# Language-conditioned adapter norm, shared feed-forward and top-1 routed experts

A Trainium2 kernel in raw Bass, and a series of changes to it. Each change is traced through the code, then its result is given.

The kernel takes eight batches of 128 tokens in two groups. It applies an adapter chosen by language, normalizes and scales the result, and picks one expert per token. The five engines run separate instruction streams that only semaphores order, and the eight PSUM banks are used again and again for transposes, router numbers, shared feed-forward and expert tiles. The gpsimd queue scatters the scaled tokens with their row numbers into `slots_x`, and the sync queue reads them back in the ranges of `PIECES`. `r_rows`, the shared feed-forward plus the input, is written to `out`, and the expert rows `y` are then scattered onto it with an add. Overflow tiles past the first `RARE` run only inside a branch.

## The inputs

The reference program's inputs, by name, type and shape:

~~~text
x: float32 [8, 128, 128]
itok_B_0_8: int32 [8]
L0_cond_W1: float32 [10, 128, 32]
L0_cond_b1: float32 [10, 32]
L0_cond_W2: float32 [10, 32, 128]
L0_cond_b2: float32 [10, 128]
L0_cond_gamma: float32 [10, 128]
L0_cond_beta: float32 [10, 128]
L0_ffn_router_w: float32 [8, 128]
L0_ffn_expert_gate: float32 [8, 128, 256]
L0_ffn_expert_up: float32 [8, 128, 256]
L0_ffn_expert_down: float32 [8, 256, 128]
L0_ffn_shared_gate: float32 [128, 256]
L0_ffn_shared_up: float32 [128, 256]
L0_ffn_shared_down: float32 [256, 128]
~~~

## The kernel

This version passes the check below. Parts that the changes do not touch are left out, as marked.

~~~python
from contextlib import ExitStack
import concourse.bass as bass
from concourse import mybir
from concourse.alu_op_type import AluOpType as ALU
P = 128
F32 = mybir.dt.float32
BF16 = mybir.dt.bfloat16
I32 = mybir.dt.int32
U32 = mybir.dt.uint32
ACT = mybir.ActivationFunctionType
AX_X = mybir.AxisListType.X
LN_EPS = 1e-5
def adaln_moe_kernel(nc, x, ids, w1rw, w2b2, lang_vecs, shared_w, expert_w, out):
    S, B, H = x.shape
    A1, L, _ = w2b2.shape
    A = A1 - 1
    E = expert_w.shape[1]
    K2 = 2
    FF = K2 * P
    T = B * S
    assert S == P and H == P and shared_w.shape[1] == 2 * FF + K2 * H
    GROUPS = 2
    GB = B // GROUPS
    OVER = (T - P) // P
    TILES = E + OVER
    RARE = 4
    FIRST, KEPT, USED = 0, E, 2 * E
    AGAIN = 2 * E + 1
    ALL = AGAIN + E
    COUNT = ALL + 1
    ROW = H + 1
    NO_TOKEN = 4 * T
    slots_x = nc.dram_tensor("slots_x", (TILES * P, ROW), F32, kind="Internal").ap()
    out_rows = out.rearrange("b s h -> (b s) h")
    with ExitStack() as ctx:
        def sb(name, shape, dt=F32):
            return ctx.enter_context(nc.sbuf_tensor(name, shape, dt))
        def sem(name):
            return ctx.enter_context(nc.semaphore(name))
        bank = [ctx.enter_context(nc.psum_tensor(f"bank{i}", [P, 512], F32)) for i in range(8)]
        ident = sb("ident", [P, P])
        tri = sb("tri", [P, P], BF16)
        ones = sb("ones", [P, P], BF16)
# ... lines 44 to 99 left out
        own = sb("own", [1, OVER])
        over_ex_f = sb("over_ex_f", [1, OVER])
        over_size = sb("over_size", [1, 1], I32)
        over_ex = sb("over_ex", [1, OVER], I32)
        x_rows = sb("x_rows", [P, B, ROW])
        sg = sb("sg", [P, 2, 512])
        hs = sb("hs", [P, K2, T])
        r_rows = sb("r_rows", [P, B, H])
        slot_x = sb("slot_x", [P, TILES, ROW])
        exT = sb("exT", [P, 2, P])
        eg = sb("eg", [P, 2, FF])
        eh = sb("eh", [P, 3, FF])
        ehT = sb("ehT", [P, 2, K2, P])
        y = sb("y", [P, TILES, H])
        x_in = [sem(f"x_in{i}") for i in range(GROUPS)]
        ids_in, vec_in, w1_in, w2_in = sem("ids_in"), sem("vec_in"), sem("w1_in"), sem("w2_in")
        sh_in, ex_in = sem("sh_in"), sem("ex_in")
        pool_const, dve_const, warm_set = sem("pool_const"), sem("dve_const"), sem("warm_set")
        lang_hot_done, params_ps, params_done = sem("lang_hot_done"), sem("params_ps"), sem("params_done")
# ... lines 119 to 124 left out
        logits_ps, top_done, tanh_done, score_done = sem("logits_ps"), sem("top_done"), sem("tanh_done"), sem("score_done")
        is_top_done, ranked_done, first_done, hot_done = sem("is_top_done"), sem("ranked_done"), sem("first_done"), sem("hot_done")
        score_pool = sem("score_pool")
        count_ps, over_n_done, pos_ps, shift_ps = sem("count_ps"), sem("over_n_done"), sem("pos_ps"), sem("shift_ps")
        home_hot_done, place_hot_done, at_home_done = sem("home_hot_done"), sem("place_hot_done"), sem("at_home_done")
        table_done, near_done, at_near_done = sem("table_done"), sem("near_done"), sem("at_near_done")
        beyond_done, far_done, at_last_done, slot_done = sem("beyond_done"), sem("far_done"), sem("at_last_done"), sem("slot_done")
        starts_step, over_ex_done = sem("starts_step"), sem("over_ex_done")
        n_ps, scaled = sem("n_ps"), sem("scaled")
        fill_x, x_out, r_out = sem("fill_x"), sem("x_out"), sem("r_out")
        sg_ps, su_ps, sg_done, hs_done = sem("sg_ps"), sem("su_ps"), sem("sg_done"), sem("hs_done")
        sd_ps, r_done = sem("sd_ps"), sem("r_done")
        PIECES = [*((E + i, E + i + 1) for i in range(RARE)), *((i, i + 2) for i in range(0, E, 2)), (E + RARE, TILES)]
        slot_x_in = [sem(f"slot_x_in{i}") for i in range(len(PIECES))]
        class Run:
            def __init__(self, name, tiles):
                self.tiles = tiles
                self.n = len(tiles)
                self.over = sum(t >= E for t in tiles)
                self.exT_ps, self.exT_done = sem(f"{name}_exT_ps"), sem(f"{name}_exT_done")
                self.gu_ps, self.eg_done, self.eh_done = sem(f"{name}_gu_ps"), sem(f"{name}_eg_done"), sem(f"{name}_eh_done")
                self.ehT_ps, self.ehT_done = sem(f"{name}_ehT_ps"), sem(f"{name}_ehT_done")
                self.y_ps, self.y_done, self.y_out = sem(f"{name}_y_ps"), sem(f"{name}_y_done"), sem(f"{name}_y_out")
        rare = Run("rare", list(range(E + RARE, TILES)))
        main = Run("main", list(range(E, E + RARE)) + list(range(E)))
        def rare_in_use(engine):
            engine.wait_ge(over_ex_done, 2)
            return engine.value_load(over_size[0:1, 0:1], min_val=0, max_val=P * OVER) > P * RARE
        def piece_of(j):
            return next(i for i, (a, b) in enumerate(PIECES) if a <= j < b)
        WARM, VEC = 4, 5
        N_ROWS, NUM, TABLE = 6, 2, 3
        X_T = (0, 1, 0, 0)
        SH_BANKS = [(0, 1), (7, 5)]
        SH_Y = (4, 6, 2, 7)
        EX_X, EX_GU, EX_H, EX_Y = (2, 5), (0, 1), (4, 7), (3, 6)
        def pair(g, odd):
            return slice(g * GB + odd, (g + 1) * GB, 2)
        PAIRS = (0, 2, 1, 3, 4, 6, 5, 7)
        def pair_no(b):
            return 2 * (b // GB) + b % 2 + 1
        def h_place(b):
            at = (b % GB) // 2
            return bank[6 + b % 2][0:A, at * S:(at + 1) * S]
        def v_place(b):
            at = (b % GB) // 2
            return bank[(2, 3, 4, 5)[2 * (b // GB) + b % 2]][:, at * H:(at + 1) * H]
        def z_place(b):
            return bank[(0, 1, 6, 7, 2, 5, 4, 7)[b]][:, 0:S]
        numbers_ps = bank[NUM][:, 0:GB * E]
        def sh_y_place(b):
            return bank[SH_Y[b % len(SH_Y)]][:, 0:H]
        HT_ACT = (0, 2, 4, 6, 5, 7)
        HT_DVE = (1, 3)
        NT_DVE = (0, 4, 6)
        NT_ACT = (1, 2, 3, 5, 7)
        def relu_done(b):
            return (hT_dve, HT_DVE.index(b) + 1) if b in HT_DVE else (hT_act, HT_ACT.index(b) + 1)
        Z_ORDER = (0, 1, 2, 3, 4, 6, 5, 7)
        def zT_ready(b):
            return zT_ps, Z_ORDER.index(b) + 1
        def z_done(b):
            return (z_act if b % 2 else z_dve, b // 2 + 1)
        def nT_done(b):
            return (nT_dve, NT_DVE.index(b) + 1) if b in NT_DVE else (nT_act, NT_ACT.index(b) + 1)
        def load_numbers(engine, row, n, high):
            values = []
            for i in range(0, n, 4):
                regs = [engine.alloc_register(f"{row.name}_{k}") for k in range(i, min(i + 4, n))]
                engine.reg_load(regs, row[0:1, i:i + len(regs)])
                values += [engine.snap(r, min_val=0, max_val=high) for r in regs]
            return values
        block = ctx.enter_context(nc.Block())
        @block.sync
        def _(sp):
            sp.dma_start(x_tok[:, 0:GB, :], x[:, 0:GB, :]).then_inc(x_in[0], 16)
            sp.dma_start(x_tok[:, GB:B, :], x[:, GB:B, :]).then_inc(x_in[1], 16)
            sp.dma_start(w2_all[:], w2b2).then_inc(w2_in, 16)
            sp.wait_ge(x_in[1], 16)
            sp.dma_start(sh_w[:], shared_w).then_inc(sh_in, 16)
            sp.wait_ge(dve_const, 3)
            sp.dma_start(slots_x.rearrange("(j p) w -> p j w", p=P),
                         empty_row[:].unsqueeze(1).to_broadcast([P, TILES, ROW])).then_inc(fill_x, 16)
            sp.wait_ge(sh_in, 16)
            sp.dma_start(ex_w[:, 0:E // 2, :], expert_w[:, 0:E // 2, :]).then_inc(ex_in, 16)
            sp.dma_start(ex_w[:, E // 2:E, :], expert_w[:, E // 2:E, :]).then_inc(ex_in, 16)
            sp.wait_ge(x_out, 16 * B)
            for i, (a, b) in enumerate(PIECES):
                sp.dma_start(slot_x[:, a:b, :], slots_x[a * P:b * P, :].rearrange("(j p) w -> p j w", p=P)
                             ).then_inc(slot_x_in[i], 16)
            for g in range(GROUPS):
                sp.wait_ge(r_done, (g + 1) * GB)
                sp.dma_start(out[g * GB:(g + 1) * GB].rearrange("b s h -> s b h"), r_rows[:, g * GB:(g + 1) * GB, :]
                             ).then_inc(r_out, 16)
            sp.wait_ge(slot_x_in[-1], 16)
            with sp.If(rare_in_use(sp)):
                sp.wait_ge(rare.y_out, 16 * rare.n)
            sp.wait_ge(main.y_out, 16 * main.n)
        @block.gpsimd
        def _(pool):
            nc.gpsimd.memset(ident[:], 0.0).then_inc(pool_const, 1)
            pool.wait_ge(pool_const, 1)
            nc.gpsimd.affine_select(out=ident[:], in_=ident[:], compare_op=ALU.not_equal, fill=1.0, base=0,
                                    pattern=[[-1, P]], channel_multiplier=1).then_inc(pool_const, 1)
            nc.gpsimd.iota(lang_no[:], [[0, 1]], base=0, channel_multiplier=1,
                           allow_small_or_imprecise_dtypes=True).then_inc(pool_const, 1)
            pool.wait_ge(ids_in, 16)
            lang = load_numbers(nc.gpsimd, ids_sb, B, L - 1)
            pool.wait_ge(w1_in, 16)
            for b in range(0, B, 2):
                nc.gpsimd.tensor_copy(w1_sel[:, b:b + 1, :], w1_all[:, bass.ds(lang[b], 1), :]).then_inc(w1_even, 1)
            nc.gpsimd.memset(tri[:], 1.0).then_inc(pool_const, 1)
            nc.gpsimd.memset(from_first[:, FIRST:E], float(P)).then_inc(pool_const, 1)
            nc.gpsimd.memset(from_first[:, KEPT:KEPT + E], 0.0).then_inc(pool_const, 1)
            nc.gpsimd.memset(from_first[:, USED:USED + 1], float(P)).then_inc(pool_const, 1)
            nc.gpsimd.memset(from_first[:, AGAIN:ALL], -float(P)).then_inc(pool_const, 1)
            nc.gpsimd.memset(from_all[:], float(P)).then_inc(pool_const, 1)
            pool.wait_ge(pool_const, 9)
            nc.gpsimd.affine_select(out=tri[:], in_=tri[:], compare_op=ALU.is_gt, fill=0.0, base=0,
                                    pattern=[[1, P]], channel_multiplier=-1).then_inc(pool_const, 1)
# ... lines 245 to 249 left out
            nc.gpsimd.affine_select(out=from_first[:, AGAIN:ALL], in_=from_first[:, AGAIN:ALL], compare_op=ALU.is_gt,
                                    fill=float(P), base=0, pattern=[[1, E]], channel_multiplier=-1).then_inc(pool_const, 1)
            pool.wait_ge(pool_const, 13)
            nc.gpsimd.affine_select(out=from_first[:, AGAIN:ALL], in_=from_first[:, AGAIN:ALL],
                                    compare_op=ALU.not_equal, fill=0.0, base=0, pattern=[[1, E]],
# ... lines 255 to 267 left out
            nc.gpsimd.iota(steps[:], [[P, OVER]], base=0, channel_multiplier=0,
                           allow_small_or_imprecise_dtypes=True).then_inc(pool_const, 1)
            nc.gpsimd.iota(x_rows[:, :, H].bitcast(I32), [[P, B]], base=0, channel_multiplier=1).then_inc(pool_const, 1)
            pool.wait_ge(tanh_done, 1)
            nc.gpsimd.tensor_scalar(score[:, 0:GB], half_tanh[:, 0:GB], 0.5, 0.5, ALU.mult, ALU.add
                                    ).then_inc(score_pool, 1)
            pool.wait_ge(pool_const, 22)
            pool.wait_ge(fill_x, 16)
            for b in range(B):
                pool.wait_ge(slot_done, b // GB + 1)
                pool.wait_ge(scaled, b + 1)
                nc.gpsimd.indirect_dma_start(
                    out=slots_x, out_offset=bass.IndirectOffsetOnAxis(ap=slot[:, b:b + 1], axis=0),
                    in_=x_rows[:, b, :], in_offset=None).then_inc(x_out, 16)
            def tiles_out(run):
                pool.wait_ge(r_out, 16 * GROUPS)
                for i, tile in enumerate(run.tiles):
                    pool.wait_ge(slot_x_in[piece_of(tile)], 16)
                    pool.wait_ge(run.y_done, i + 1)
                    nc.gpsimd.indirect_dma_start(
                        out=out_rows,
                        out_offset=bass.IndirectOffsetOnAxis(ap=slot_x[:, tile, H:H + 1].bitcast(U32), axis=0),
                        in_=y[:, tile, :], in_offset=None, bounds_check=T - 1, oob_is_err=False,
                        compute_op=ALU.add).then_inc(run.y_out, 16)
            with nc.gpsimd.If(rare_in_use(nc.gpsimd)):
                tiles_out(rare)
            tiles_out(main)
        @block.tensor
        def _(pe):
            def keep_warm(bk, n, blocks=4):
                for _ in range(n):
                    nc.tensor.matmul(bank[bk][:, 0:blocks * P], warm[:], warm[:].unsqueeze(1).to_broadcast([P, blocks, P]),
                                     start=True, stop=True)
            def turn_tokens(g):
                pe.wait_ge(x_in[g], 16)
                for b in range(g * GB, (g + 1) * GB):
                    half = 2 * g + (b % GB) // 2
                    at = b % 2 if g == 0 else b % GB
                    last = nc.tensor.transpose(bank[X_T[half]][:, at * S:(at + 1) * S], x_tok[:, b, :], ident[:])
                    if b % 2:
                        last.then_inc(xT_ps, 1)
            def start_v(g):
                for odd in range(2):
                    nc.tensor.matmul(bank[2 + 2 * g + odd][:, 0:2 * H], ident[:], x_tok[:, pair(g, odd), :],
                                     start=True, stop=False, skip_group_check=True)
            def adapter_down(g):
                for b in PAIRS[g * GB:(g + 1) * GB]:
                    if g:
                        pe.wait_ge(xT_act, 2)
                    else:
                        pe.wait_ge(xT_act if b < 2 else xT_dve, 1)
                    pe.wait_ge(w1_odd if b % 2 else w1_even, b // 2 + 1)
                    last = nc.tensor.matmul(h_place(b), w1_sel[:, b, :], xT[:, b, :], start=True, stop=True)
                    if b % GB >= 2:
                        last.then_inc(hT_ps, 1)
            def adapter_up(b):
                pe.wait_ge(*relu_done(b))
                last = nc.tensor.matmul(v_place(b), hT[:, b, :], w2_all[:, bass.ds(lang[b], 1), :], start=False,
                                        stop=(b % GB >= 2), skip_group_check=True)
                if b % GB >= 2:
                    last.then_inc(v_ps, 1)
            def turn_z(b):
                pe.wait_ge(*z_done(b))
                if b == 5:
                    pe.wait_ge(*z_done(7))
                if b == 4:
                    pe.wait_ge(place_hot_done, 1)
                nc.tensor.transpose(z_place(b), z[:, b, :], ident[:]).then_inc(zT_ps, 1)
            pe.wait_ge(warm_set, 1)
            keep_warm(WARM, 7)
            pe.wait_ge(pool_const, 2)
            turn_tokens(0)
            start_v(0)
            pe.wait_ge(ids_in, 16)
            lang = load_numbers(nc.tensor, ids_sb, B, L - 1)
            pe.wait_ge(vec_in, 16)
            pe.wait_ge(lang_hot_done, 1)
            nc.tensor.matmul(bank[VEC][0:A, 0:B], vec_rows[:, 0:A], lang_hot[:], start=True, stop=True)
            nc.tensor.matmul(bank[VEC][:, B:2 * B], vec_rows[:, A:A + H], lang_hot[:], start=True, stop=True)
            nc.tensor.matmul(bank[VEC][:, 2 * B:3 * B], vec_rows[:, A + H:A + 2 * H], lang_hot[:], start=True, stop=True
                             ).then_inc(params_ps, 1)
            adapter_down(0)
            turn_tokens(1)
            pe.wait_ge(w2_in, 16)
# ... lines 352 to 356 left out
            start_v(1)
            for b in PAIRS[GB:B]:
                adapter_up(b)
            keep_warm(1, 2)
            for b in range(GB):
                turn_z(b)
            def router(g):
                for b in range(g * GB, (g + 1) * GB):
                    pe.wait_ge(*nT_done(b))
                    last = nc.tensor.matmul(numbers_ps[:, (b % GB) * E:(b % GB + 1) * E], nT[:, b, :], rw,
                                            start=True, stop=True)
                last.then_inc(logits_ps, 1)
            def shared_up(i, u, first=0, end=GB):
                g, k = i // K2, i % K2
                if i >= 2:
                    pe.wait_ge(hs_done, i - 1)
                last = nc.tensor.matmul(bank[SH_BANKS[k][u]][:, first * S:end * S],
                                        sh_w[:, u * FF + k * P:u * FF + (k + 1) * P],
                                        nT[:, g * GB + first:g * GB + end, :], start=True, stop=True)
                if end == GB:
                    last.then_inc(su_ps if u else sg_ps, 1)
            def shared_down(b):
                pe.wait_ge(hs_done, K2 * (b // GB + 1))
# ... lines 380 to 383 left out
                if b >= len(SH_Y):
                    pe.wait_ge(r_done, b - len(SH_Y) + 1)
                for k in range(K2):
                    last = nc.tensor.matmul(sh_y_place(b), hs[:, k, b * S:(b + 1) * S],
# ... lines 388 to 390 left out
            def turn_n(g):
                if g:
                    pe.wait_ge(scaled, GB)
                for b in range(g * GB, (g + 1) * GB):
                    last = nc.tensor.transpose(bank[N_ROWS][:, (b % GB) * H:(b % GB + 1) * H], nT[:, b, :], ident[:])
                last.then_inc(n_ps, 1)
            def count(g):
                pe.wait_ge(hot_done, g + 1)
                for b in range(g * GB, (g + 1) * GB):
                    last = nc.tensor.matmul(bank[TABLE][0:E, COUNT:COUNT + 1], hot[:, b, :], ones[:, 0:1],
                                            start=False, stop=False, skip_group_check=True)
                last.then_inc(count_ps, 1)
            def places(g):
                at = numbers_ps
                nc.tensor.matmul(at, tri[:], hot[:, g * GB:(g + 1) * GB, :], start=True, stop=False,
                                 skip_group_check=True)
                for b in range((g + 1) * GB - 1):
                    after = max(b + 1, g * GB) - g * GB
                    last = nc.tensor.matmul(at[:, after * E:GB * E], ones[:],
                                            hot[:, b:b + 1, :].to_broadcast([P, GB - after, E]),
                                            start=False, stop=(b == (g + 1) * GB - 2), skip_group_check=True)
                last.then_inc(pos_ps, 1)
# ... lines 413 to 449 left out
            def expert_tiles(run, expert):
                def turn_x(i):
                    pe.wait_ge(slot_x_in[piece_of(run.tiles[i])], 16)
                    if i >= 2:
                        pe.wait_ge(run.exT_done, i - 1)
                    nc.tensor.transpose(bank[EX_X[i % 2]][:, 0:P], slot_x[:, run.tiles[i], 0:H], ident[:]
                                        ).then_inc(run.exT_ps, 1)
                def gate_up(i):
                    pe.wait_ge(run.exT_done, i + 1)
                    if i >= 2:
                        pe.wait_ge(run.eh_done, i - 1)
                    if i < run.over:
                        last = nc.tensor.matmul(bank[EX_GU[i % 2]][:], exT[:, i % 2, :],
                                                ex_w[:, bass.ds(expert[i], 1), 0:2 * FF], start=True, stop=True)
                    else:
                        for k in range(2 * K2):
                            last = nc.tensor.matmul(bank[EX_GU[i % 2]][:, k * P:(k + 1) * P],
                                                    ex_w[:, expert[i], k * P:(k + 1) * P], exT[:, i % 2, :],
                                                    start=True, stop=True)
                    last.then_inc(run.gu_ps, 1)
                def turn_h(i):
                    pe.wait_ge(run.eh_done, i + 1)
                    if i >= 2:
                        pe.wait_ge(run.ehT_done, i - 1)
                    for k in range(K2):
                        last = nc.tensor.transpose(bank[EX_H[i % 2]][:, k * P:(k + 1) * P],
                                                   eh[:, i % 3, k * P:(k + 1) * P], ident[:])
                    last.then_inc(run.ehT_ps, 1)
                def down(i):
                    if i < run.over:
                        pe.wait_ge(run.ehT_done, i + 1)
                    else:
                        pe.wait_ge(run.eh_done, i + 1)
                    if i >= 2:
                        pe.wait_ge(run.y_done, i - 1)
                    for k in range(K2):
                        hidden = ehT[:, i % 2, k, :] if i < run.over else eh[:, i % 3, k * P:(k + 1) * P]
                        last = nc.tensor.matmul(bank[EX_Y[i % 2]][:, 0:H], hidden,
                                                ex_w[:, bass.ds(expert[i], 1), 2 * FF + k * H:2 * FF + (k + 1) * H],
                                                start=(k == 0), stop=(k == K2 - 1))
                    last.then_inc(run.y_ps, 1)
                turn_x(0)
                for i in range(run.n + 2):
                    if i + 1 < run.n:
                        turn_x(i + 1)
                    if i - 2 >= run.over:
                        down(i - 2)
                    if i < run.n:
                        gate_up(i)
                    if 0 <= i - 2 < run.over:
                        down(i - 2)
                    if 1 <= i <= run.over:
                        turn_h(i - 1)
            pe.wait_ge(r_done, B)
            pe.wait_ge(ex_in, 32)
            with nc.tensor.If(rare_used):
                expert_tiles(rare, expert[RARE:])
                pe.wait_ge(rare.y_done, rare.n)
            expert_tiles(main, expert[:RARE] + list(range(E)))
        @block.scalar
        def _(act):
            act.dma_start(ids_sb[:], ids.rearrange("(a b) -> a b", a=1).to_broadcast([L, B])).then_inc(ids_in, 16)
            act.dma_start(w1_rw[:], w1rw).then_inc(w1_in, 16)
            act.dma_start(vec_rows[:], lang_vecs).then_inc(vec_in, 16)
            act.wait_ge(warm_set, 2)
            nc.scalar.activation(std[:, 0:1], eps[:], ACT.Sqrt)
            def relu(b):
                act.wait_ge(hT_ps, pair_no(b))
                nc.scalar.activation(hT[0:A, b, :], h_place(b), ACT.Relu, bias=params[0:A, b:b + 1]
                                     ).then_inc(hT_act, 1)
            def deviation(g):
                act.wait_ge(mv_done, (g + 1) * GB)
                nc.scalar.activation(std[:, g * GB:(g + 1) * GB], mv[:, g * GB:(g + 1) * GB, 1], ACT.Sqrt, bias=eps[:]
                                     ).then_inc(std_done, 1)
            def normalize(b):
                act.wait_ge(z_bias_done, b // GB + 1)
                nc.scalar.activation(z[:, b, :], v_place(b), ACT.Identity, scale=rstd[:, b:b + 1],
                                     bias=z_bias[:, b:b + 1]).then_inc(z_act, 1)
            def affine(b):
                act.wait_ge(*zT_ready(b))
                nc.scalar.activation(nT[:, b, :], z_place(b), ACT.Identity, scale=params[:, B + b:B + b + 1],
                                     bias=params[:, 2 * B + b:2 * B + b + 1]).then_inc(nT_act, 1)
            def half_tanhs(g):
                act.wait_ge(top_done, g + 1)
                nc.scalar.activation(half_tanh[:, g * GB:(g + 1) * GB], top[:, g * GB:(g + 1) * GB], ACT.Tanh, scale=0.5
                                     ).then_inc(tanh_done, 1)
            def gate_silu(i):
                act.wait_ge(sg_ps, i + 1)
                if i >= 2:
                    act.wait_ge(hs_done, i - 1)
                nc.scalar.activation(sg[:, i % 2, :], bank[SH_BANKS[i % K2][0]][:], ACT.Silu).then_inc(sg_done, 1)
            def scale_rows(b):
                act.wait_ge(n_ps, b // GB + 1)
                act.wait_ge(score_done if b // GB else score_pool, 1)
                nc.scalar.activation(x_rows[:, b, 0:H], bank[N_ROWS][:, (b % GB) * H:(b % GB + 1) * H],
                                     ACT.Copy, scale=score[:, b:b + 1]).then_inc(scaled, 1)
            act.wait_ge(xT_ps, 1)
            nc.scalar.activation(xT[:, 0:2, :], bank[X_T[0]][:, 0:2 * S], ACT.Copy).then_inc(xT_act, 1)
            act.wait_ge(params_done, 1)
            relu(0)
            relu(2)
            act.wait_ge(xT_ps, 4)
            nc.scalar.activation(xT[:, GB:B, :], bank[X_T[2]][:], ACT.Copy).then_inc(xT_act, 1)
            for b in PAIRS[GB:B]:
# ... lines 554 to 556 left out
            normalize(3)
            act.wait_ge(params_done, 2)
            affine(1)
            affine(2)
            affine(3)
            deviation(1)
            act.wait_ge(std_done, GROUPS)
            nc.scalar.activation(half_tanh[:, B - 1:B], eps[:], ACT.Silu)
            half_tanhs(0)
            for b in range(GB):
                scale_rows(b)
            normalize(5)
            normalize(7)
            affine(5)
            affine(7)
            gate_silu(0)
            half_tanhs(1)
            for b in range(GB, B):
                scale_rows(b)
            for i in range(1, 2 * K2):
                gate_silu(i)
            def expert_tiles(run):
                def x_evacuate(i):
                    act.wait_ge(run.exT_ps, i + 1)
                    if i >= 2:
                        act.wait_ge(run.gu_ps, i - 1)
                    nc.scalar.activation(exT[:, i % 2, :], bank[EX_X[i % 2]][:, 0:P], ACT.Copy).then_inc(run.exT_done, 1)
                def h_evacuate(i):
                    act.wait_ge(run.ehT_ps, i + 1)
                    if i >= 2:
                        act.wait_ge(run.y_ps, i - 1)
                    nc.scalar.activation(ehT[:, i % 2, :, :], bank[EX_H[i % 2]][:, 0:FF], ACT.Copy).then_inc(run.ehT_done, 1)
                x_evacuate(0)
                for i in range(run.n + 1):
                    if i + 1 < run.n:
                        x_evacuate(i + 1)
                    if i < run.n:
                        act.wait_ge(run.gu_ps, i + 1)
                        if i >= 2:
                            act.wait_ge(run.eh_done, i - 1)
                        nc.scalar.activation(eg[:, i % 2, :], bank[EX_GU[i % 2]][:, 0:FF], ACT.Silu
                                             ).then_inc(run.eg_done, 1)
                    if 1 <= i <= run.over:
                        h_evacuate(i - 1)
            with nc.scalar.If(rare_in_use(nc.scalar)):
                expert_tiles(rare)
                act.wait_ge(rare.eh_done, rare.n)
            expert_tiles(main)
        @block.vector
        def _(dve):
            nc.vector.memset(warm[:], 0.0).then_inc(warm_set, 1)
            nc.vector.memset(eps[:], LN_EPS).then_inc(warm_set, 1)
            nc.vector.memset(hT[A:A + 1, :, :], 1.0).then_inc(dve_const, 1)
            nc.vector.memset(empty_row[:], 0.0).then_inc(dve_const, 1)
            dve.wait_ge(dve_const, 2)
            nc.vector.memset(empty_row[:, H:ROW].bitcast(I32), NO_TOKEN).then_inc(dve_const, 1)
            nc.vector.memset(ones[:], 1.0).then_inc(dve_const, 1)
            dve.wait_ge(ids_in, 16)
# ... lines 615 to 618 left out
            def select_w1(b):
                nc.vector.tensor_copy(w1_sel[:, b:b + 1, :], w1_all[:, bass.ds(lang[b], 1), :]).then_inc(w1_odd, 1)
            def relu(b):
                dve.wait_ge(hT_ps, pair_no(b))
                nc.vector.tensor_scalar(hT[0:A, b, :], h_place(b), params[0:A, b:b + 1], 0.0,
                                        ALU.add, ALU.max).then_inc(hT_dve, 1)
            def statistics(b):
                dve.wait_ge(v_ps, pair_no(b))
                nc.vector.bn_stats(stats[:, b, :], v_place(b)).then_inc(stats_done, 1)
            def mean_var(b):
                dve.wait_ge(stats_done, PAIRS.index(b) + 1)
                nc.vector.bn_aggr(mv[:, b, :], stats[:, b, :]).then_inc(mv_done, 1)
            def deviation(g):
                dve.wait_ge(std_done, g + 1)
                nc.vector.reciprocal(rstd[:, g * GB:(g + 1) * GB], std[:, g * GB:(g + 1) * GB]).then_inc(rstd_done, 1)
            def bias_of_z(g):
                dve.wait_ge(rstd_done, g + 1)
                nc.vector.scalar_tensor_tensor(out=z_bias[:, g * GB:(g + 1) * GB], in0=mv[:, g * GB:(g + 1) * GB, 0],
                                               scalar=-1.0, in1=rstd[:, g * GB:(g + 1) * GB],
                                               op0=ALU.mult, op1=ALU.mult).then_inc(z_bias_done, 1)
            def normalize(b):
                dve.wait_ge(rstd_done, b // GB + 1)
                nc.vector.tensor_scalar(z[:, b, :], v_place(b), mv[:, b, 0:1], rstd[:, b:b + 1],
                                        ALU.subtract, ALU.mult).then_inc(z_dve, 1)
            def affine(b):
                dve.wait_ge(*zT_ready(b))
                dve.wait_ge(params_done, 2)
                nc.vector.tensor_scalar(nT[:, b, :], z_place(b), params[:, B + b:B + b + 1],
                                        params[:, 2 * B + b:2 * B + b + 1], ALU.mult, ALU.add).then_inc(nT_dve, 1)
# ... lines 648 to 672 left out
            def shared_hidden(i):
                g, k = i // K2, i % K2
                dve.wait_ge(sg_done, i + 1)
                dve.wait_ge(su_ps, i + 1)
                nc.vector.tensor_tensor(hs[:, k, g * GB * S:(g + 1) * GB * S], sg[:, i % 2, :], bank[SH_BANKS[k][1]][:],
                                        ALU.mult).then_inc(hs_done, 1)
            def residual(b):
                dve.wait_ge(sd_ps, b + 1)
                nc.vector.tensor_tensor(r_rows[:, b, :], sh_y_place(b), x_tok[:, b, :], ALU.add).then_inc(r_done, 1)
            def of(g, t):
                return t[:, g * GB:(g + 1) * GB]
            def numbers(g):
                return numbers_ps.rearrange("p (b e) -> p b e", b=GB)
            def every_batch(row):
                return row.unsqueeze(1).to_broadcast([P, GB, E])
            def find_top(g):
                dve.wait_ge(logits_ps, g + 1)
                nc.vector.tensor_reduce(of(g, top), numbers(g), AX_X, ALU.max).then_inc(top_done, 1)
            def find_is_top(g):
                dve.wait_ge(top_done, g + 1)
                nc.vector.tensor_tensor(of(g, is_top), numbers(g), of(g, top).unsqueeze(2).to_broadcast([P, GB, E]),
                                        ALU.is_equal).then_inc(is_top_done, 1)
            def find_ranked(g):
                dve.wait_ge(is_top_done, g + 1)
                nc.vector.tensor_tensor(of(g, ranked), of(g, is_top), every_batch(rev[:]), ALU.mult).then_inc(ranked_done, 1)
            def find_first(g):
                dve.wait_ge(ranked_done, g + 1)
                nc.vector.tensor_reduce(of(g, first), of(g, ranked), AX_X, ALU.max).then_inc(first_done, 1)
            def find_hot(g):
                dve.wait_ge(first_done, g + 1)
                nc.vector.tensor_tensor(of(g, hot), of(g, ranked), of(g, first).unsqueeze(2).to_broadcast([P, GB, E]),
                                        ALU.is_equal).then_inc(hot_done, 1)
            def find_over_n(g):
                dve.wait_ge(count_ps, g + 1)
                if g:
                    dve.wait_ge(over_n_done, g)
                nc.vector.tensor_scalar(over_k[:], thresholds[:], bank[TABLE][0:E, COUNT:COUNT + 1], None, ALU.is_lt,
                                        ALU.add, accum_out=over_n[:, g:g + 1]).then_inc(over_n_done, 1)
            def find_home_hot(g):
                dve.wait_ge(hot_done, g + 1)
                nc.vector.tensor_tensor(of(g, home_hot), of(g, hot), every_batch(home[:]), ALU.mult).then_inc(home_hot_done, 1)
            def find_place_hot(g):
                dve.wait_ge(pos_ps, g + 1)
                nc.vector.tensor_tensor(of(g, place_hot), numbers(g), of(g, hot), ALU.mult).then_inc(place_hot_done, 1)
            def find_at_home(g):
                dve.wait_ge(home_hot_done, g + 1)
                dve.wait_ge(place_hot_done, g + 1)
                nc.vector.tensor_tensor(of(g, at_home), of(g, place_hot), of(g, home_hot), ALU.add).then_inc(at_home_done, 1)
            def find_slot(g):
                dve.wait_ge(at_last_done, g + 1)
                with nc.allow_low_precision(reason="whole numbers below 2**11"):
                    nc.vector.tensor_reduce(of(g, slot), of(g, at_last), AX_X, ALU.add).then_inc(slot_done, 1)
            dve.wait_ge(pool_const, 22)
            find_top(0)
# ... lines 727 to 740 left out
            dve.wait_ge(near_done, 1)
            dve.wait_ge(at_home_done, 1)
            nc.vector.tensor_tensor(of(0, at_last), of(0, near), of(0, at_home), ALU.add).then_inc(at_last_done, 1)
            find_slot(0)
            nc.vector.tensor_copy(table[:], bank[TABLE][:, 0:AGAIN]).then_inc(table_done, 1)
            normalize(4)
            normalize(6)
            affine(4)
            affine(6)
            find_top(1)
            find_is_top(1)
            find_ranked(1)
            find_first(1)
            find_hot(1)
            find_home_hot(1)
            find_over_n(1)
            find_place_hot(1)
            dve.wait_ge(tanh_done, 2)
            nc.vector.tensor_scalar(of(1, score), of(1, half_tanh), 0.5, 0.5, ALU.mult, ALU.add).then_inc(score_done, 1)
            dve.wait_ge(place_hot_done, 2)
            dve.wait_ge(table_done, 1)
# ... lines 762 to 770 left out
                                           in1=every_batch(bank[TABLE][:, AGAIN:AGAIN + E]),
                                           op0=ALU.is_ge, op1=ALU.mult).then_inc(far_done, 1)
            dve.wait_ge(near_done, 2)
            dve.wait_ge(at_home_done, 2)
            nc.vector.tensor_tensor(at_near[:], of(1, near), of(1, at_home), ALU.add).then_inc(at_near_done, 1)
            dve.wait_ge(far_done, 1)
            dve.wait_ge(at_near_done, 1)
            nc.vector.tensor_tensor(of(1, at_last), far[:], at_near[:], ALU.add).then_inc(at_last_done, 1)
            find_slot(1)
            shared_hidden(0)
            shared_hidden(1)
            nc.vector.tensor_tensor(starts_kept[:], table[0:1, FIRST:E], table[0:1, KEPT:KEPT + E], ALU.add
                                    ).then_inc(starts_step, 1)
            nc.vector.tensor_tensor(past[:, :, 0, :], table[0:1, 1:E].unsqueeze(1).to_broadcast([1, OVER, E - 1]),
                                    bounds[:], ALU.is_le).then_inc(starts_step, 1)
            nc.vector.tensor_scalar(own[:], steps[:], table[0:1, USED:USED + 1], float(E - 1), ALU.is_ge, ALU.mult
                                    ).then_inc(starts_step, 1)
            dve.wait_ge(starts_step, 3)
            nc.vector.tensor_tensor(starts[:], starts_kept[:], bank[TABLE][0:1, AGAIN:ALL], ALU.add).then_inc(starts_step, 1)
            dve.wait_ge(starts_step, 4)
            nc.vector.tensor_tensor(past[:, :, 1, :], starts[:, 1:E].unsqueeze(1).to_broadcast([1, OVER, E - 1]),
# ... lines 792 to 804 left out
            def expert_tiles(run):
                def gated(i):
                    dve.wait_ge(run.eg_done, i + 1)
                    if i >= 3:
                        dve.wait_ge(run.ehT_ps if i - 3 < run.over else run.y_ps, i - 2)
                    nc.vector.tensor_tensor(eh[:, i % 3, :], eg[:, i % 2, :], bank[EX_GU[i % 2]][:, FF:2 * FF],
                                            ALU.mult).then_inc(run.eh_done, 1)
                def y_copy(i):
                    dve.wait_ge(run.y_ps, i + 1)
                    nc.vector.tensor_copy(y[:, run.tiles[i], :], bank[EX_Y[i % 2]][:, 0:H]).then_inc(run.y_done, 1)
                for i in range(run.n + 2):
                    if i >= 2:
                        y_copy(i - 2)
                    if i < run.n:
                        gated(i)
            with nc.vector.If(rare_in_use(nc.vector)):
                expert_tiles(rare)
            expert_tiles(main)
def kernel(**inputs):
    import numpy as _np
    import concourse.bacc as _bacc
    from concourse import mybir as _mybir
    from concourse.bass_utils import run_bass_kernel_spmd as _run
    a = {name: _np.asarray(value) for name, value in inputs.items()}
    L, H, A = a["L0_cond_W1"].shape
    E, _, FF = a["L0_ffn_expert_gate"].shape
# ... lines 831 to 845 left out
    for name, value in packed.items():
        value = _np.ascontiguousarray(value)
        arrays[f"in_{name}_dram"] = value
        args.append(nc.dram_tensor(f"in_{name}_dram", value.shape, _mybir.dt.from_np(value.dtype), kind="ExternalInput").ap())
    out = nc.dram_tensor("out_dram", a["x"].shape, _mybir.dt.float32, kind="ExternalOutput").ap()
# ... lines 851 to 854 left out
~~~

## The check

Each version is built for the chip and then run in the instruction-level simulator with its race detector on. The run must end, and the outputs must be finite and agree with the reference within bounds. A version can fail by a data race (a PSUM bank conflict among them), a semaphore race, a deadlock, NaN or inf, wrong values, a read of memory that it has not written, or a refusal by the build. The simulator fills memory that was never written with NaN and refuses most reads of bytes that still belong to an earlier tile.

## Change 1, to the kernel above

This one passes the check and is taken as given; a later change starts from it.

~~~diff
--- before.py
+++ after.py
@@ -134,7 +134,7 @@
         fill_x, x_out, r_out = sem("fill_x"), sem("x_out"), sem("r_out")
         sg_ps, su_ps, sg_done, hs_done = sem("sg_ps"), sem("su_ps"), sem("sg_done"), sem("hs_done")
         sd_ps, r_done = sem("sd_ps"), sem("r_done")
-        PIECES = [*((E + i, E + i + 1) for i in range(RARE)), *((i, i + 2) for i in range(0, E, 2)), (E + RARE, TILES)]
+        PIECES = [(E, E + 1), (E + 1, E + RARE), (0, 3), (3, E), (E + RARE, TILES)]
         slot_x_in = [sem(f"slot_x_in{i}") for i in range(len(PIECES))]
         class Run:
             def __init__(self, name, tiles):
@@ -170,7 +170,7 @@
             at = (b % GB) // 2
             return bank[(2, 3, 4, 5)[2 * (b // GB) + b % 2]][:, at * H:(at + 1) * H]
         def z_place(b):
-            return bank[(0, 1, 6, 7, 2, 5, 4, 7)[b]][:, 0:S]
+            return bank[(0, 1, 6, 7, 7, 5, 4, 2)[b]][:, 0:S]
         numbers_ps = bank[NUM][:, 0:GB * E]
         def sh_y_place(b):
             return bank[SH_Y[b % len(SH_Y)]][:, 0:H]
@@ -198,14 +198,12 @@
         @block.sync
         def _(sp):
             sp.dma_start(x_tok[:, 0:GB, :], x[:, 0:GB, :]).then_inc(x_in[0], 16)
-            sp.dma_start(x_tok[:, GB:B, :], x[:, GB:B, :]).then_inc(x_in[1], 16)
+            sp.dma_start(vec_rows[:], lang_vecs).then_inc(vec_in, 16)
             sp.dma_start(w2_all[:], w2b2).then_inc(w2_in, 16)
-            sp.wait_ge(x_in[1], 16)
             sp.dma_start(sh_w[:], shared_w).then_inc(sh_in, 16)
             sp.wait_ge(dve_const, 3)
             sp.dma_start(slots_x.rearrange("(j p) w -> p j w", p=P),
                          empty_row[:].unsqueeze(1).to_broadcast([P, TILES, ROW])).then_inc(fill_x, 16)
-            sp.wait_ge(sh_in, 16)
             sp.dma_start(ex_w[:, 0:E // 2, :], expert_w[:, 0:E // 2, :]).then_inc(ex_in, 16)
             sp.dma_start(ex_w[:, E // 2:E, :], expert_w[:, E // 2:E, :]).then_inc(ex_in, 16)
             sp.wait_ge(x_out, 16 * B)
@@ -330,16 +328,17 @@
                 pe.wait_ge(*z_done(b))
                 if b == 5:
                     pe.wait_ge(*z_done(7))
-                if b == 4:
+                if b == 7:
                     pe.wait_ge(place_hot_done, 1)
                 nc.tensor.transpose(z_place(b), z[:, b, :], ident[:]).then_inc(zT_ps, 1)
             pe.wait_ge(warm_set, 1)
-            keep_warm(WARM, 7)
+            keep_warm(WARM, 4)
+            pe.wait_ge(ids_in, 16)
+            lang = load_numbers(nc.tensor, ids_sb, B, L - 1)
+            keep_warm(WARM, 3)
             pe.wait_ge(pool_const, 2)
             turn_tokens(0)
             start_v(0)
-            pe.wait_ge(ids_in, 16)
-            lang = load_numbers(nc.tensor, ids_sb, B, L - 1)
             pe.wait_ge(vec_in, 16)
             pe.wait_ge(lang_hot_done, 1)
             nc.tensor.matmul(bank[VEC][0:A, 0:B], vec_rows[:, 0:A], lang_hot[:], start=True, stop=True)
@@ -363,6 +362,7 @@
             def router(g):
                 for b in range(g * GB, (g + 1) * GB):
                     pe.wait_ge(*nT_done(b))
+                for b in range(g * GB, (g + 1) * GB):
                     last = nc.tensor.matmul(numbers_ps[:, (b % GB) * E:(b % GB + 1) * E], nT[:, b, :], rw,
                                             start=True, stop=True)
                 last.then_inc(logits_ps, 1)
@@ -510,7 +510,7 @@
         def _(act):
             act.dma_start(ids_sb[:], ids.rearrange("(a b) -> a b", a=1).to_broadcast([L, B])).then_inc(ids_in, 16)
             act.dma_start(w1_rw[:], w1rw).then_inc(w1_in, 16)
-            act.dma_start(vec_rows[:], lang_vecs).then_inc(vec_in, 16)
+            act.dma_start(x_tok[:, GB:B, :], x[:, GB:B, :]).then_inc(x_in[1], 16)
             act.wait_ge(warm_set, 2)
             nc.scalar.activation(std[:, 0:1], eps[:], ACT.Sqrt)
             def relu(b):
@@ -563,12 +563,13 @@
             act.wait_ge(std_done, GROUPS)
             nc.scalar.activation(half_tanh[:, B - 1:B], eps[:], ACT.Silu)
             half_tanhs(0)
-            for b in range(GB):
-                scale_rows(b)
             normalize(5)
             normalize(7)
+            scale_rows(0)
             affine(5)
             affine(7)
+            for b in range(1, GB):
+                scale_rows(b)
             gate_silu(0)
             half_tanhs(1)
             for b in range(GB, B):
@@ -747,6 +748,7 @@
             normalize(6)
             affine(4)
             affine(6)
+            shared_hidden(0)
             find_top(1)
             find_is_top(1)
             find_ranked(1)
@@ -777,7 +779,6 @@
             dve.wait_ge(at_near_done, 1)
             nc.vector.tensor_tensor(of(1, at_last), far[:], at_near[:], ALU.add).then_inc(at_last_done, 1)
             find_slot(1)
-            shared_hidden(0)
             shared_hidden(1)
             nc.vector.tensor_tensor(starts_kept[:], table[0:1, FIRST:E], table[0:1, KEPT:KEPT + E], ALU.add
                                     ).then_inc(starts_step, 1)
~~~

## Change 2, to the kernel above

~~~diff
--- before.py
+++ after.py
@@ -170,7 +170,7 @@
             at = (b % GB) // 2
             return bank[(2, 3, 4, 5)[2 * (b // GB) + b % 2]][:, at * H:(at + 1) * H]
         def z_place(b):
-            return bank[(0, 1, 6, 7, 2, 5, 4, 7)[b]][:, 0:S]
+            return bank[(0, 1, 6, 7, 7, 5, 4, 2)[b]][:, 0:S]
         numbers_ps = bank[NUM][:, 0:GB * E]
         def sh_y_place(b):
             return bank[SH_Y[b % len(SH_Y)]][:, 0:H]
@@ -330,7 +330,7 @@
                 pe.wait_ge(*z_done(b))
                 if b == 5:
                     pe.wait_ge(*z_done(7))
-                if b == 4:
+                if b == 7:
                     pe.wait_ge(place_hot_done, 1)
                 nc.tensor.transpose(z_place(b), z[:, b, :], ident[:]).then_inc(zT_ps, 1)
             pe.wait_ge(warm_set, 1)
~~~

The change puts z_place(4) in bank 7 and z_place(7) in bank 2, and moves the wait on place_hot_done in turn_z from b == 4 to b == 7. Two things are to be checked: whether affine(3) has read z_place(3) from bank 7 before turn_z(4) writes there, and whether affine(7) has read z_place(7) from bank 2 before router(1) writes numbers_ps.

`affine(3)` reads bank 7 on the scalar engine and raises `nT_act` to 3. `router(0)` waits for `nT_done(3)`, which is `nT_act` 3, before the matmul that raises `logits_ps` to 1. `find_top(0)` waits for that, and `normalize(4)` stands behind it on the vector queue. `turn_z(4)` waits for `z_done(4)`, `z_dve` 3, raised by `normalize(4)`. The read of bank 7 is over when `turn_z(4)` writes.

Bank 2 is `numbers_ps` and now `z_place(7)`. `affine(7)` reads its 128 columns after `zT_ps` 8 and raises `nT_act` to 5. `router(1)` stands behind `turn_z(7)`, since its b = 7 needs `nT_act` 5. Its loop waits one batch at a time: at b = 4 it waits for `nT_dve` 2 and at once writes `numbers_ps[:, 0:E]`. That count comes from `affine(4)`, which reads bank 7.

The waits for `nT_act` 4 and 5 follow at b = 5 and b = 7. No wait holds the first matmul behind `affine(7)`, so a tensor write and a scalar read are unordered in bank 2. The Trainium skill's page "PSUM — Partial Sum Buffer" says that the hardware does not arbitrate such a pair.

Verdict: it fails with a data race.

Result: the version failed with a data race.

~~~text
PsumBankConflict: PSUM bank conflict (core 0): Activation READ(bank2) and the earlier PE WRITE(bank2) both use PSUM bank 2, partitions 0-31, and nothing orders them: the earlier instruction is PE instruction #72 and engine Activation is only synchronized with PE instructions through #71. Two engines may not access one 2048-byte PSUM bank within the same 32-partition quadrant at the same time, reads included and whether or not their bytes overlap (here partitions 0-127 on PE and 0-127 on Activation): the bank is one single-ported RAM per partition and the hardware does not arbitrate. On trn2 the NEFF runs to completion and NRT reports TRAINIUM_NC_ERROR_TYPE_PSUM_COLLISION (NRT_EXEC_COMPLETED_WITH_ERR, code 1004), a colliding read can return corrupted data and a colliding Activation or DVE write is mostly dropped; measured for every pairing of a PE write, an Activation read or write and a DVE read or write in one block, clean across quadrants and across banks. Order the two with a semaphore wait, or put them on different banks. (neuron-cc's scheduler fences such pairs, in a pass concourse does not run; Tile serializes the accesses to each PSUM bank.)
[cut]
~~~

## Change 3, on top of change 1

~~~diff
--- before.py
+++ after.py
@@ -563,13 +563,12 @@
             act.wait_ge(std_done, GROUPS)
             nc.scalar.activation(half_tanh[:, B - 1:B], eps[:], ACT.Silu)
             half_tanhs(0)
+            for b in range(GB):
+                scale_rows(b)
             normalize(5)
             normalize(7)
-            scale_rows(0)
             affine(5)
             affine(7)
-            for b in range(1, GB):
-                scale_rows(b)
             gate_silu(0)
             half_tanhs(1)
             for b in range(GB, B):
~~~

The change moves scale_rows for the first group on the scalar engine back ahead of normalize(5) and normalize(7). Two things are to be checked: whether n_ps and score_pool can reach 1 without waiting for normalize(5) or normalize(7), and whether shared_hidden(0), placed before find_top(1), gets sg_done from gate_silu(0) without a cycle of waits.

`scale_rows(0)` to `scale_rows(3)` wait for `n_ps` 1 and `score_pool` 1. The gpsimd queue raises `score_pool` after `tanh_done` 1, which `half_tanhs(0)` raises just ahead of them on the scalar queue. `n_ps` 1 comes from `turn_n(0)`, which has no wait of its own at g = 0. The kernel above has this same scalar order and passes, so `turn_n(0)` stands ahead of `turn_z(5)`, the tensor step that awaits `normalize(5)` through `z_act` 3. That queue order is unchanged, and `turn_z(4)` and `turn_z(6)` wait for `z_dve` 3 and 4, from the vector engine. Neither count needs `normalize(5)` or `normalize(7)`.

Ahead of `gate_silu(0)`, `affine(5)` and `affine(7)` wait for `zT_ps` 7 and 8. These need `z_act` 3 and 4 and `place_hot_done` 1, which `at_home_done` 1 covers before the vector queue reaches `normalize(4)`. The vector engine reaches `shared_hidden(0)` with `zT_ps` 5 and 6.

The version it starts from already supplies `sg_ps` and `su_ps` to `shared_hidden(0)` at that place. The diff touches only the scalar queue, where `scaled` rises earlier and `z_act` 3 and 4 come behind `n_ps` 1 and `score_pool` 1, which need neither, so no circle closes. `scaled` 4 no longer covers `affine(5)` and `affine(7)`: for bank 2, `router(1)` waits for `nT_act` 5 before it writes, and for bank 5, `scaled` 4 did not cover `affine(5)` in the kernel above either.

Verdict: it passes the check.

Result: the version passed the check.

## Change 4, to the kernel above

~~~diff
--- before.py
+++ after.py
@@ -334,12 +334,13 @@
                     pe.wait_ge(place_hot_done, 1)
                 nc.tensor.transpose(z_place(b), z[:, b, :], ident[:]).then_inc(zT_ps, 1)
             pe.wait_ge(warm_set, 1)
-            keep_warm(WARM, 7)
+            keep_warm(WARM, 4)
+            pe.wait_ge(ids_in, 16)
+            lang = load_numbers(nc.tensor, ids_sb, B, L - 1)
+            keep_warm(WARM, 3)
             pe.wait_ge(pool_const, 2)
             turn_tokens(0)
             start_v(0)
-            pe.wait_ge(ids_in, 16)
-            lang = load_numbers(nc.tensor, ids_sb, B, L - 1)
             pe.wait_ge(vec_in, 16)
             pe.wait_ge(lang_hot_done, 1)
             nc.tensor.matmul(bank[VEC][0:A, 0:B], vec_rows[:, 0:A], lang_hot[:], start=True, stop=True)
~~~

The change moves the tensor engine's wait on ids_in and its load_numbers ahead of turn_tokens(0), between two parts of a split keep_warm. Two things are to be checked: whether ids_in can reach 16 without waiting on later tensor-engine work, and whether the values in lang, read at the new place, are still the right ones when adapter_up uses them.

`ids_in` is raised by the scalar queue's first line, the `act.dma_start` into `ids_sb`, with no wait ahead of it. Its source is the input `ids`. The tensor engine now reaches `pe.wait_ge(ids_in, 16)` after `warm_set` 1, raised by the vector engine's first memset, and after four warm matmuls. None of these asks for `xT_ps` or anything else that the tensor engine raises later. The wait on `pool_const` 2 now comes behind it; the gpsimd queue raises that count ahead of its own wait on `ids_in`. No circle closes.

`load_numbers` reads `ids_sb` after the full 16, which the Trainium skill's page "DMA: Bandwidth & Descriptors" gives as the count at which all data has landed. The one printed line that writes `ids_sb` is that load, so an earlier read returns the same numbers. Each register is snapped into `lang`, and `adapter_up` indexes `w2_all` with `lang[b]`, after the assignment as in the kernel's order.

The split `keep_warm` still issues 4 + 3 = 7 matmuls into bank `WARM`, all ahead of `turn_tokens(0)`. The sequence of PSUM writes on the tensor engine is unchanged.

Verdict: it passes the check.

Result: the version passed the check.
